# A change to a kernel

A Trainium2 kernel in Tile. Each change is traced through the code before it is run; then its result is given, and at the end why.

## The kernel

This version passes the check below.

~~~python
import math
from contextlib import ExitStack, nullcontext
import concourse.bass as bass
import concourse.tile as tile
from concourse import mybir
from concourse._compat import with_exitstack
F32 = mybir.dt.float32
I32 = mybir.dt.int32
AF = mybir.ActivationFunctionType
ALU = mybir.AluOpType
AX = mybir.AxisListType
PSUM = bass.MemoryType.PSUM
P = 128
EPS = 1e-5
E = 8
G = 2
BK = 256
H0, DK0, DV0 = 4, 32, 64
H1, D1 = 8, 16
_COLS = {}
def _region(B, T):
    return BK + B // G * T
def _blocks(B, T):
    return B // G * T * 2 // BK + E - 1
def _layout(T):
    nc_ = T // P
    at = 0
    for name, n in (
        ("ident", P),
        ("causal", P),
        ("cos", nc_ * 2 * H0 * (DK0 // 2)),
        ("sin", nc_ * 2 * H0 * (DK0 // 2)),
        ("dec1", 2 * H1),
        ("hm0", H0),
        ("hm1", H1),
        ("sm0", H0 * DV0),
        ("sm1", H1 * D1),
        ("gp0", 1),
        ("gp1", 1),
        ("tri", E * E),
        ("ones", P),
        ("reset", E * (nc_ + 1)),
        ("first", E),
        ("e128", E),
        ("blk", 64),
    ):
        _COLS[name] = (at, at + n)
        at += n
    return at
def _constants(B, T):
    import numpy as np
    n = _layout(T)
    c = np.zeros((P, n), np.float64)
    def col(name):
        a, b = _COLS[name]
        return c[:, a:b]
    p = np.arange(P)
    col("ident")[:] = np.eye(P)
    col("causal")[:] = p[:, None] <= p[None, :]
    g0 = 1.0 - np.exp2(-5.0 - np.arange(H0))
    lo, hi = np.log(1.0 / 512.0), np.log(1.0 / 32.0)
    g1 = (1.0 - np.exp(np.linspace(lo, hi, H1))).astype(np.float32).astype(np.float64)
    half = DK0 // 2
    inv = (1.0 / np.float32(10000.0) ** (np.arange(0, DK0, 2, dtype=np.float32) / np.float32(DK0))).astype(np.float32)
    freqs = (np.arange(T, dtype=np.float32)[:, None] * inv[None, :]).astype(np.float64)
    f = freqs.reshape(T // P, P, half).transpose(1, 0, 2)[:, :, None, None, :]
    d = np.stack([g0[None, :] ** (p[:, None] + 1) * DK0**-0.5, g0[None, :] ** -(p[:, None] + 1.0)], 1)
    d = d[:, None, :, :, None]
    col("cos")[:] = (np.cos(f) * d).reshape(P, -1)
    col("sin")[:] = (np.sin(f) * d).reshape(P, -1)
    col("dec1")[:] = np.stack([g1[None, :] ** (p[:, None] + 1), g1[None, :] ** -(p[:, None] + 1.0)], 1).reshape(P, -1)
    h0, h1 = p // DK0, p // D1
    col("hm0")[:] = h0[:, None] == np.arange(H0)[None, :]
    col("hm1")[:] = h1[:, None] == np.arange(H1)[None, :]
    col("gp0")[:] = (g0**P)[h0][:, None]
    col("gp1")[:] = (g1**P)[h1][:, None]
    col("sm0")[:] = (h0[:, None] == np.arange(H0 * DV0)[None, :] // DV0) * col("gp0")
    col("sm1")[:] = (h1[:, None] == np.arange(H1 * D1)[None, :] // D1) * col("gp1")
    e = np.arange(E)
    col("tri")[:] = (e[None, :] < e[:, None]).astype(np.float64).reshape(1, -1)
    col("ones")[:] = 1.0
    r = np.ones((E, T // P + 1))
    r[:, 0] = 0.0
    col("reset")[:] = r.reshape(1, -1)
    col("first")[:] = e * _region(B, T) + BK - 1.0
    col("e128")[:] = e * float(P)
    col("blk")[:] = BK * np.arange(64.0)
    return c.astype(np.float32)
@with_exitstack
def two_layers(
    ctx: ExitStack,
    tc: tile.TileContext,
    x: bass.AP,
    w_in0: bass.AP,
    w_o0: bass.AP,
    gnw0: bass.AP,
    router0: bass.AP,
    ex0: bass.AP,
    w_in1: bass.AP,
    w1: bass.AP,
    w2: bass.AP,
    gnw1: bass.AP,
    gnb1: bass.AP,
    router1: bass.AP,
    ex1: bass.AP,
    consts: bass.AP,
    out: bass.AP,
):
    nc = tc.nc
    B, T, D = x.shape
    C = T // P
    assert D == P and T == 512
    NF0, NF1 = ex0.shape[1] // (3 * P), ex1.shape[1] // (3 * P)
    HV0 = H0 * DV0
    GB = B // G
    RS, NBLK = _region(B, T), _blocks(B, T)
    J = BK // P
    wp = ctx.enter_context(tc.tile_pool(name="wp", bufs=1))
    dp = ctx.enter_context(tc.tile_pool(name="dp", bufs=1, space=bass.MemoryType.DRAM))
    xp = ctx.enter_context(tc.tile_pool(name="xp", bufs=2))
    ap = ctx.enter_context(tc.tile_pool(name="ap", bufs=2))
    sp = ctx.enter_context(tc.tile_pool(name="sp", bufs=2))
    gp = ctx.enter_context(tc.tile_pool(name="gp", bufs=2))
    bp = ctx.enter_context(tc.tile_pool(name="bp", bufs=3))
    fp = ctx.enter_context(tc.tile_pool(name="fp", bufs=3))
    ps_g = ctx.enter_context(tc.tile_pool(name="ps_g", bufs=2, space=PSUM))
    ps_u = ctx.enter_context(tc.tile_pool(name="ps_u", bufs=2, space=PSUM))
    ps_o = ctx.enter_context(tc.tile_pool(name="ps_o", bufs=1, space=PSUM))
    ps_a = ctx.enter_context(tc.tile_pool(name="ps_a", bufs=3, space=PSUM))
    def load_x(b):
        t = xp.tile([P, C, D], F32, tag="x0", name=f"x0_{b}")
        nc.sync.dma_start(out=t, in_=x[b].rearrange("(c p) d -> p c d", p=P))
        return t
    x_next = load_x(0)
    cs = wp.tile([P, consts.shape[1]], F32, name="cs")
    nc.scalar.dma_start(out=cs, in_=consts)
    def const(name):
        a, b = _COLS[name]
        return cs[:, a:b]
    def loaded(name, src, shape):
        t = wp.tile(shape, F32, name=name)
        nc.sync.dma_start(out=t, in_=src)
        return t
    w_in0_sb = loaded("w_in0_sb", w_in0, [P, w_in0.shape[1]])
    w_o0_sb = loaded("w_o0_sb", w_o0.rearrange("(j p) d -> p j d", p=P), [P, HV0 // P, D])
    gnw0_sb = loaded("gnw0_sb", gnw0, [P, 1])
    router0_sb = loaded("router0_sb", router0, [P, E])
    w_in1_sb = loaded("w_in1_sb", w_in1, [P, w_in1.shape[1]])
    w1_sb = loaded("w1_sb", w1, [P, D])
    w2_sb = loaded("w2_sb", w2, [P, D])
    gnw1_sb = loaded("gnw1_sb", gnw1, [P, 1])
    gnb1_sb = loaded("gnb1_sb", gnb1, [P, 1])
    router1_sb = loaded("router1_sb", router1, [P, E])
    nhalf = wp.tile([P, C * H1], F32, name="nhalf")
    nc.gpsimd.memset(nhalf, -0.5)
    ident = const("ident")
    causal = const("causal")
    cos = const("cos").rearrange("p (c g i) -> p c g i", c=C, i=DK0 // 2)
    sin = const("sin").rearrange("p (c g i) -> p c g i", c=C, i=DK0 // 2)
    zeros = wp.tile([P, J, D], F32, name="zeros")
    nc.gpsimd.memset(zeros, 0.0)
    rows_in, rows_out = {}, {}
    for l in range(2):
        for g in range(G):
            t = dp.tile([E * RS, D], F32, name=f"rin_{l}_{g}")
            for e in range(E):
                nc.sync.dma_start(
                    out=t[e * RS : e * RS + BK, :].rearrange("(j p) d -> p j d", p=P), in_=zeros
                )
            rows_in[l, g] = t
            rows_out[l, g] = dp.tile([NBLK * BK, D], F32, name=f"rout_{l}_{g}")
    nc.vector.tensor_scalar(w_o0_sb, w_o0_sb, gnw0_sb, None, ALU.mult)
    def psum_a(name):
        return ps_a.tile([P, 512], F32, tag="psa", name=name)
    def transposed(src, name, tag, bufs=2):
        pt = psum_a(f"pt_{name}")
        for c in range(C):
            nc.tensor.transpose(pt[:, bass.ts(c, P)], src[:, c, :], ident)
        t = xp.tile([P, T], F32, bufs=bufs, tag=tag, name=name)
        nc.scalar.copy(t, pt)
        return t
    def inv_std(var, shape, scale, name):
        n = shape[1]
        for k in shape[2:]:
            n *= k
        ve = sp.tile([P, n], F32, tag=f"ve{n}", name=f"ve_{name}")
        nc.gpsimd.tensor_scalar(ve, var, scale, EPS, ALU.mult, ALU.add)
        rs = sp.tile([P, n], F32, tag=f"rs{n}", name=f"rs_{name}")
        nc.gpsimd.tensor_tensor(rs, ve, nhalf[:, :n], ALU.pow)
        return rs
    def layernorm(r, name, tag, bufs=2):
        stats = sp.tile([P, C, nc.vector.BN_STATS_DIM], F32, tag="stats", name=f"st_{name}")
        mv = sp.tile([P, C, nc.vector.BN_AGGR_DIM], F32, tag="mv", name=f"mv_{name}")
        for c in range(C):
            nc.vector.bn_stats(stats[:, c, :], r[:, c, :])
        for c in range(C):
            nc.vector.bn_aggr(mv[:, c, :], stats[:, c, :])
        rs = inv_std(mv[:, :, 1], [P, C], 1.0, name)
        y = xp.tile([P, C, D], F32, tag=tag, name=name, bufs=bufs)
        for c in range(C):
            nc.vector.tensor_scalar(
                y[:, c, :], r[:, c, :], mv[:, c, 0:1], rs[:, c : c + 1], ALU.subtract, ALU.mult
            )
        return y
    class Group:
        def __init__(self, l, g):
            self.name = f"{l}_{g}"
            self.rows, self.results = rows_in[l, g], rows_out[l, g]
            self.mm = gp.tile([P, GB, 2, C, E], F32, tag="mm", name=f"mm_{self.name}")
            self.slot = gp.tile([P, GB, 2, C], F32, tag="slot", name=f"slot_{self.name}")
            self.w = gp.tile([P, GB, 2, C], F32, tag="gw", name=f"gw_{self.name}")
            self.place = gp.tile([P, GB * 2 * C], I32, tag="place", name=f"place_{self.name}")
            self.blocks = gp.tile([1, 2 * NBLK], I32, tag="blocks", name=f"blocks_{self.name}")
            self.used = const("first")
    def route(b, xt, xT, router, softmax_first, group, name):
        S = [P, C, E]
        k = b % GB
        mm = group.mm[:, k]
        pl = psum_a(f"pl_{name}")
        for c in range(C):
            nc.tensor.matmul(
                pl[:, c * E : (c + 1) * E], xT[:, bass.ts(c, P)], router, start=True, stop=True
            )
        lg = sp.tile(S, F32, tag="lg", name=f"lg_{name}")
        nc.vector.tensor_copy(lg, pl[:, : C * E].rearrange("p (c e) -> p c e", e=E))
        yield
        big = [P, C, E, E]
        lj = lg[:, :, None, :].to_broadcast(big)
        le = lg[:, :, :, None].to_broadcast(big)
        gt = sp.tile(big, F32, tag="gt", name=f"gt_{name}")
        eq = sp.tile(big, F32, tag="eq", name=f"eq_{name}")
        nc.vector.tensor_tensor(gt, lj, le, ALU.is_gt)
        nc.vector.tensor_tensor(eq, lj, le, ALU.is_equal)
        tri = const("tri")[:, None, :].to_broadcast([P, C, E * E])
        flat = eq.rearrange("p c e j -> p c (e j)")
        nc.vector.tensor_tensor(flat, flat, tri, ALU.mult)
        nc.vector.tensor_tensor(gt, gt, eq, ALU.add)
        rank = sp.tile(S, F32, tag="rank", name=f"rank_{name}")
        nc.vector.tensor_reduce(rank, gt, AX.X, ALU.add)
        yield
        ms = sp.tile(S, F32, tag="ms", name=f"ms_{name}")
        nc.vector.tensor_scalar(ms, rank, 2.0, None, ALU.is_lt)
        pc = psum_a(f"pc_{name}")
        nc.tensor.matmul(pc[:, : C * E], causal, ms, start=True, stop=True)
        nc.tensor.matmul(
            pc[:, C * E : 2 * C * E],
            const("ones"),
            ms.rearrange("p c e -> p e c"),
            start=True,
            stop=True,
        )
        nc.vector.tensor_scalar(mm[:, 0], rank, 0.0, None, ALU.is_equal)
        nc.vector.tensor_scalar(mm[:, 1], rank, 1.0, None, ALU.is_equal)
        run = sp.tile([P, E, C + 1], F32, tag="run", name=f"run_{name}")
        nc.vector.tensor_copy(run[:, :, 0], group.used)
        nc.vector.tensor_copy(
            run[:, :, 1:], pc[:, C * E : 2 * C * E].rearrange("p (e c) -> p e c", c=C)
        )
        upto = sp.tile([P, E, C + 1], F32, tag="upto", name=f"upto_{name}")
        nc.vector.tensor_tensor_scan(
            upto.rearrange("p e c -> p (e c)"),
            const("reset"),
            run.rearrange("p e c -> p (e c)"),
            0.0,
            ALU.mult,
            ALU.add,
        )
        group.used = upto[:, :, C]
        row = sp.tile(S, F32, tag="row", name=f"row_{name}")
        nc.vector.tensor_tensor(
            row,
            pc[:, : C * E].rearrange("p (c e) -> p c e", e=E),
            upto[:, :, :C].rearrange("p e c -> p c e"),
            ALU.add,
        )
        pick = sp.tile([P, 2, C, E], F32, tag="pick", name=f"pick_{name}")
        nc.vector.tensor_tensor(
            pick.rearrange("p k c e -> p k (c e)"),
            mm.rearrange("p k c e -> p k (c e)"),
            row.rearrange("p c e -> p (c e)")[:, None, :].to_broadcast([P, 2, C * E]),
            ALU.mult,
        )
        nc.vector.tensor_reduce(group.slot[:, k], pick, AX.X, ALU.add)
        at = sp.tile([P, 2 * C], I32, tag="at", name=f"at_{name}")
        nc.vector.tensor_copy(at, group.slot[:, k].rearrange("p k c -> p (k c)"))
        for i in range(2):
            for c in range(C):
                n = i * C + c
                put = nc.gpsimd.indirect_dma_start(
                    out=group.rows,
                    out_offset=bass.IndirectOffsetOnAxis(ap=at[:, n : n + 1], axis=0),
                    in_=xt[:, c, :],
                    in_offset=None,
                )
                tc.add_to_no_dep_group(f"rows_{group.name}", put.ins)
                tc.declare_no_dep(put.ins, group=f"rows_{group.name}", reason="other rows")
        yield
        v1 = sp.tile([P, C], F32, tag="v1", name=f"v1_{name}")
        nc.vector.tensor_reduce(v1, lg, AX.X, ALU.max)
        z = sp.tile(S, F32, tag="z", name=f"z_{name}")
        nc.vector.tensor_tensor(z, lg, v1[:, :, None].to_broadcast(S), ALU.subtract)
        yield
        sec = sp.tile(S, F32, tag="sec", name=f"sec_{name}")
        if softmax_first:
            th = sp.tile(S, F32, tag="th", name=f"th_{name}")
            nc.scalar.activation(th, z, AF.Tanh, scale=0.5)
            den = sp.tile(S, F32, tag="den", name=f"den_{name}")
            nc.vector.tensor_scalar(den, th, -1.0, 1.0, ALU.mult, ALU.add)
            rec = sp.tile(S, F32, tag="rec", name=f"rec_{name}")
            nc.vector.reciprocal(rec, den)
            ex = sp.tile(S, F32, tag="ex", name=f"ex_{name}")
            nc.vector.scalar_tensor_tensor(ex, th, 1.0, rec, ALU.add, ALU.mult)
            total = sp.tile([P, C], F32, tag="total", name=f"total_{name}")
            nc.vector.tensor_reduce(total, ex, AX.X, ALU.add)
            rtot = sp.tile([P, C], F32, tag="rtot", name=f"rtot_{name}")
            nc.vector.reciprocal(rtot, total)
            yield
            nc.vector.tensor_tensor(sec, ex, mm[:, 1], ALU.mult)
            e2 = sp.tile([P, C], F32, tag="e2", name=f"e2_{name}")
            nc.vector.tensor_reduce(e2, sec, AX.X, ALU.add)
            dif = sp.tile([P, C], F32, tag="dif", name=f"dif_{name}")
            nc.vector.scalar_tensor_tensor(dif, e2, -1.0, rtot, ALU.add, ALU.mult)
        else:
            nc.vector.tensor_tensor(sec, z, mm[:, 1], ALU.mult)
            dif = sp.tile([P, C], F32, tag="dif", name=f"dif_{name}")
            nc.vector.tensor_reduce(dif, sec, AX.X, ALU.add)
        td = sp.tile([P, C], F32, tag="td", name=f"td_{name}")
        nc.scalar.activation(td, dif, AF.Tanh, scale=0.5)
        yield
        nc.vector.tensor_scalar(group.w[:, k, 0], td, -0.5, 0.5, ALU.mult, ALU.add)
        nc.vector.tensor_scalar(group.w[:, k, 1], td, 0.5, 0.5, ALU.mult, ALU.add)
    def sort(group):
        n = group.name
        first, blk = const("first"), const("blk")
        count = sp.tile([P, E], F32, tag="count", name=f"count_{n}")
        nc.vector.tensor_tensor(count, group.used, first, ALU.subtract)
        most = GB * T // BK
        some = [P, E, most]
        gt = sp.tile(some, F32, bufs=1, tag="gtn", name=f"gtn_{n}")
        nc.vector.tensor_tensor(
            gt,
            count[:, :, None].to_broadcast(some),
            blk[:, None, :most].to_broadcast(some),
            ALU.is_gt,
        )
        size = sp.tile([P, E], F32, tag="size", name=f"size_{n}")
        nc.vector.tensor_reduce(size, gt, AX.X, ALU.add)
        nc.vector.tensor_scalar(size, size, float(BK), None, ALU.mult)
        end = sp.tile([P, E], F32, tag="end", name=f"end_{n}")
        nc.vector.tensor_tensor_scan(end, const("ones")[:, :E], size, 0.0, ALU.mult, ALU.add)
        begin = sp.tile([P, E], F32, tag="begin", name=f"begin_{n}")
        nc.vector.tensor_tensor(begin, end, size, ALU.subtract)
        all_ = [1, NBLK, E]
        def over(v):
            return v[:1, None, :].to_broadcast(all_)
        at = blk[:1, :NBLK, None].to_broadcast(all_)
        mine = sp.tile(all_, F32, bufs=1, tag="mine", name=f"mine_{n}")
        nc.vector.tensor_tensor(mine, at, over(begin), ALU.is_ge)
        less = sp.tile(all_, F32, bufs=1, tag="less", name=f"less_{n}")
        nc.vector.tensor_tensor(less, at, over(end), ALU.is_lt)
        nc.vector.tensor_tensor(mine, mine, less, ALU.mult)
        start = sp.tile(all_, F32, bufs=1, tag="start", name=f"start_{n}")
        nc.vector.tensor_tensor(start, at, over(begin), ALU.subtract)
        top = sp.tile([P, E], F32, tag="top", name=f"top_{n}")
        nc.vector.tensor_scalar(top, count, float(-BK), None, ALU.add)
        nc.vector.tensor_tensor(start, start, over(top), ALU.min)
        nc.vector.tensor_tensor(start, start, over(first), ALU.add)
        nc.vector.tensor_scalar(start, start, 1.0, None, ALU.add)
        nc.vector.tensor_tensor(start, start, mine, ALU.mult)
        bt = sp.tile([1, 2, NBLK], F32, bufs=1, tag="bt", name=f"bt_{n}")
        nc.vector.tensor_reduce(bt[:, 0], start, AX.X, ALU.add)
        nc.vector.tensor_tensor(mine, mine, over(const("e128")), ALU.mult)
        nc.vector.tensor_reduce(bt[:, 1], mine, AX.X, ALU.add)
        nc.vector.tensor_copy(group.blocks, bt.rearrange("p k n -> p (k n)"))
        yield
        R = GB * 2 * C
        each = [P, R, E]
        def wide(v):
            return v[:, None, :].to_broadcast(each)
        shift = sp.tile([P, E], F32, tag="shift", name=f"shift_{n}")
        nc.vector.scalar_tensor_tensor(shift, begin, -1.0, first, ALU.add, ALU.subtract)
        from_ = sp.tile([P, E], F32, tag="from", name=f"from_{n}")
        nc.vector.scalar_tensor_tensor(from_, size, float(1 - BK), first, ALU.add, ALU.add)
        late = sp.tile([P, E], F32, tag="late", name=f"late_{n}")
        nc.vector.tensor_tensor(late, size, count, ALU.subtract)
        slot = group.slot.rearrange("p b k c -> p (b k c)")
        mm = group.mm.rearrange("p b k c e -> p (b k c) e")
        pos = sp.tile(each, F32, bufs=1, tag="pos", name=f"pos_{n}")
        nc.vector.tensor_tensor(pos, slot[:, :, None].to_broadcast(each), wide(from_), ALU.is_ge)
        nc.vector.tensor_tensor(pos, pos, wide(late), ALU.mult)
        nc.vector.tensor_tensor(pos, pos, wide(shift), ALU.add)
        nc.vector.tensor_tensor(pos, pos, mm, ALU.mult)
        add = sp.tile([P, R], F32, bufs=1, tag="addp", name=f"addp_{n}")
        nc.vector.tensor_reduce(add, pos, AX.X, ALU.add)
        nc.vector.tensor_tensor(group.place, add, slot, ALU.add)
        yield
    def retention(H, dv, q_k_v, sm, gp, hm, result, name):
        hv = H * dv
        HB = 512 // P
        state = None
        for c in range(C):
            qk, v = q_k_v(c)
            yield
            pq = psum_a(f"pq_{name}_{c}")
            for j in range(2):
                nc.tensor.transpose(pq[:, bass.ts(j, P)], qk[:, bass.ts(j, P)], ident)
            qkT = ap.tile([P, 2, P], F32, tag="qkT", name=f"qkT_{name}_{c}")
            nc.scalar.copy(qkT.rearrange("p a t -> p (a t)"), pq[:, : 2 * P])
            qm = ap.tile([P, H, P], F32, tag="qm", name=f"qm_{name}_{c}")
            shape = [P, H, P]
            nc.vector.tensor_tensor(
                qm,
                qkT[:, 0, None, :].to_broadcast(shape),
                hm[:, :, None].to_broadcast(shape),
                ALU.mult,
            )
            yield
            scT = ap.tile([P, H, P], F32, tag="scT", name=f"scT_{name}_{c}")
            for i in range(H // HB):
                psc = psum_a(f"psc_{name}_{c}_{i}").rearrange("p (h t) -> p h t", t=P)
                nc.tensor.matmul(
                    psc, qkT[:, 1, :], qm[:, i * HB : (i + 1) * HB, :], start=True, stop=True
                )
                nc.vector.tensor_tensor(
                    scT[:, i * HB : (i + 1) * HB, :],
                    psc,
                    causal[:, None, :].to_broadcast([P, HB, P]),
                    ALU.mult,
                )
            yield
            po = psum_a(f"po_{name}_{c}")
            if state is not None:
                nc.tensor.matmul(po[:, :hv], qkT[:, 0, :], state, start=True, stop=False)
            for h in range(H):
                nc.tensor.matmul(
                    po[:, h * dv : (h + 1) * dv],
                    scT[:, h, :],
                    v[:, h * dv : (h + 1) * dv],
                    start=state is None,
                    stop=state is None or h == H - 1,
                )
            result(c, po[:, :hv])
            if c + 1 < C:
                pk = psum_a(f"pk_{name}_{c}")
                nc.tensor.matmul(pk[:, :hv], qk[:, P : 2 * P], v, start=True, stop=True)
                new = ap.tile([P, hv], F32, tag=f"state{H}", name=f"state_{name}_{c}")
                nc.vector.tensor_tensor(new, pk[:, :hv], sm, ALU.mult)
                if state is not None:
                    both = ap.tile([P, hv], F32, tag=f"state{H}b", name=f"stateb_{name}_{c}")
                    nc.vector.scalar_tensor_tensor(both, state, gp, new, ALU.mult, ALU.add)
                    new = both
                state = new
            yield
    def attention0(b, xt, group):
        n = f"a0_{b}"
        xT = transposed(xt, f"xT_{n}", "xT0", 1)
        yield
        og = ap.tile([P, C, HV0], F32, bufs=1, tag="og", name=f"og_{n}")
        ss = sp.tile([P, C, H0], F32, tag="ss", name=f"ss_{n}")
        gates = {}
        def q_k_v(c):
            lhsT = xT[:, bass.ts(c, P)]
            pa = psum_a(f"pa_{n}_{c}")
            nc.tensor.matmul(pa, lhsT, w_in0_sb[:, :512], start=True, stop=True)
            pb = psum_a(f"pb_{n}_{c}")
            nc.tensor.matmul(pb[:, :HV0], lhsT, w_in0_sb[:, 512:], start=True, stop=True)
            half = DK0 // 2
            shape = [P, 2 * H0, 2, half]
            src = pa[:, : 2 * P].rearrange("p (g s i) -> p g s i", s=2, i=half)
            qa = ap.tile(shape, F32, bufs=1, tag="qa", name=f"qa_{n}_{c}")
            qb = ap.tile(shape, F32, bufs=1, tag="qb", name=f"qb_{n}_{c}")
            nc.vector.tensor_tensor(qa, src, cos[:, c, :, None, :].to_broadcast(shape), ALU.mult)
            nc.vector.tensor_tensor(qb, src, sin[:, c, :, None, :].to_broadcast(shape), ALU.mult)
            v = ap.tile([P, HV0], F32, tag="v0", name=f"v_{n}_{c}")
            nc.scalar.copy(v, pa[:, 2 * P :])
            qk = ap.tile([P, 2 * P], F32, tag="qk0", name=f"qk_{n}_{c}")
            dst = qk.rearrange("p (g s i) -> p g s i", s=2, i=half)
            nc.gpsimd.tensor_tensor(dst[:, :, 0, :], qa[:, :, 0, :], qb[:, :, 1, :], ALU.subtract)
            nc.gpsimd.tensor_tensor(dst[:, :, 1, :], qa[:, :, 1, :], qb[:, :, 0, :], ALU.add)
            sg = ap.tile([P, HV0], F32, tag="sg0", name=f"sg_{n}_{c}")
            nc.scalar.activation(sg, pb[:, :HV0], AF.Silu)
            gates[c] = sg
            return qk, v
        def result(c, po):
            sq = ap.tile([P, H0, DV0], F32, bufs=1, tag="sq0", name=f"sq_{n}_{c}")
            nc.scalar.activation(sq.rearrange("p h e -> p (h e)"), po, AF.Square)
            nc.vector.tensor_reduce(ss[:, c, :], sq, AX.X, ALU.add)
            nc.vector.tensor_tensor(og[:, c, :], po, gates.pop(c), ALU.mult)
        yield from retention(H0, DV0, q_k_v, const("sm0"), const("gp0"), const("hm0"), result, n)
        rs = inv_std(ss.rearrange("p c h -> p (c h)"), [P, C * H0], 1.0 / DV0, n)
        heads = og.rearrange("p c (h e) -> p (c h) e", e=DV0)
        nc.vector.tensor_tensor(
            heads, heads, rs[:, :, None].to_broadcast([P, C * H0, DV0]), ALU.mult
        )
        yield
        onT = []
        for j in range(HV0 // P):
            pt = psum_a(f"pon_{n}_{j}")
            for c in range(C):
                nc.tensor.transpose(pt[:, bass.ts(c, P)], og[:, c, bass.ts(j, P)], ident)
            t = ap.tile([P, T], F32, bufs=1, tag=f"onT{j}", name=f"onT_{n}_{j}")
            nc.scalar.copy(t, pt)
            onT.append(t)
            yield
        py = psum_a(f"py_{n}")
        for c in range(C):
            for j, t in enumerate(onT):
                nc.tensor.matmul(
                    py[:, bass.ts(c, P)],
                    t[:, bass.ts(c, P)],
                    w_o0_sb[:, j, :],
                    start=j == 0,
                    stop=j == len(onT) - 1,
                )
        r = ap.tile([P, C, D], F32, bufs=1, tag="r", name=f"r_{n}")
        nc.vector.tensor_tensor(r, py.rearrange("p (c d) -> p c d", d=D), xt, ALU.add)
        yield
        x1 = layernorm(r, f"x1_{b}", "xr", B + 2)
        yield
        x1T = transposed(x1, f"x1T_{b}", "x1T")
        yield
        yield from route(b, x1, x1T, router0_sb, True, group, f"f0_{b}")
        return x1
    def attention1(b, xt, group):
        n = f"a1_{b}"
        xT = transposed(xt, f"xT_{n}", "x2T", 1)
        yield
        pg = psum_a(f"pg_{n}")
        nc.tensor.matmul(pg, w1_sb, xT, start=True, stop=True)
        sg = ap.tile([P, T], F32, bufs=1, tag="sg1", name=f"sg_{n}")
        nc.scalar.activation(sg, pg, AF.Silu)
        yield
        o = ap.tile([P, C * H1, D1], F32, bufs=1, tag="o1", name=f"o_{n}")
        def q_k_v(c):
            pa = psum_a(f"pa_{n}_{c}")
            nc.tensor.matmul(
                pa[:, : 3 * P], xT[:, bass.ts(c, P)], w_in1_sb, start=True, stop=True
            )
            qk = ap.tile([P, 2 * P], F32, tag="qk1", name=f"qk_{n}_{c}")
            shape = [P, 2 * H1, D1]
            nc.vector.tensor_tensor(
                qk.rearrange("p (g i) -> p g i", i=D1),
                pa[:, : 2 * P].rearrange("p (g i) -> p g i", i=D1),
                const("dec1")[:, :, None].to_broadcast(shape),
                ALU.mult,
            )
            v = ap.tile([P, D], F32, tag="v1", name=f"v_{n}_{c}")
            nc.scalar.copy(v, pa[:, 2 * P : 3 * P])
            return qk, v
        def result(c, po):
            nc.scalar.copy(o[:, c * H1 : (c + 1) * H1, :].rearrange("p h e -> p (h e)"), po)
        yield from retention(H1, D1, q_k_v, const("sm1"), const("gp1"), const("hm1"), result, n)
        G = C * H1
        shape = [P, G, D1]
        su = sp.tile([P, G], F32, tag="su", name=f"su_{n}")
        nc.vector.tensor_reduce(su, o, AX.X, ALU.add)
        mu = sp.tile([P, G], F32, tag="mu", name=f"mu_{n}")
        nc.vector.tensor_scalar(mu, su, 1.0 / D1, None, ALU.mult)
        nc.vector.tensor_tensor(o, o, mu[:, :, None].to_broadcast(shape), ALU.subtract)
        sq = ap.tile(shape, F32, bufs=1, tag="sq1", name=f"sq_{n}")
        nc.scalar.activation(sq, o, AF.Square)
        va = sp.tile([P, G], F32, tag="va", name=f"va_{n}")
        nc.vector.tensor_reduce(va, sq, AX.X, ALU.add)
        yield
        rs = inv_std(va, [P, G], 1.0 / D1, n)
        nc.vector.tensor_tensor(o, o, rs[:, :, None].to_broadcast(shape), ALU.mult)
        ret = o.rearrange("p (c h) e -> p c (h e)", c=C)
        yield
        pt = psum_a(f"pret_{n}")
        for c in range(C):
            nc.tensor.transpose(pt[:, bass.ts(c, P)], ret[:, c, :], ident)
        rT = ap.tile([P, T], F32, bufs=1, tag="rT", name=f"rT_{n}")
        nc.vector.tensor_scalar(rT, pt, gnw1_sb, gnb1_sb, ALU.mult, ALU.add)
        nc.gpsimd.tensor_tensor(rT, rT, sg, ALU.add)
        yield
        py = psum_a(f"py_{n}")
        for c in range(C):
            nc.tensor.matmul(
                py[:, bass.ts(c, P)], rT[:, bass.ts(c, P)], w2_sb, start=True, stop=True
            )
        r = ap.tile([P, C, D], F32, bufs=1, tag="r", name=f"r_{n}")
        nc.vector.tensor_tensor(r, py.rearrange("p (c d) -> p c d", d=D), xt, ALU.add)
        yield
        x3 = layernorm(r, f"x3_{b}", "xr", B + 2)
        yield
        x3T = transposed(x3, f"x3T_{b}", "x3T")
        yield
        yield from route(b, x3, x3T, router1_sb, False, group, f"f1_{b}")
        return x3
    def experts(group, ex, nf):
        F = nf * P
        U = 512 // BK
        def down(i, w, h):
            py = ps_o.tile([P, J, D], F32, tag="pso", name=f"py_{group.name}_{i}")
            for j in range(J):
                for f in range(nf):
                    nc.tensor.matmul(
                        py[:, j, :],
                        h[:, f, bass.ts(j, P)],
                        w[:, 2 * F + f * P : 2 * F + (f + 1) * P],
                        start=f == 0,
                        stop=f == nf - 1,
                    )
            yb = bp.tile([P, J, D], F32, tag="yb", name=f"yb_{group.name}_{i}")
            nc.scalar.copy(yb, py)
            nc.sync.dma_start(
                out=group.results[bass.ts(i, BK), :].rearrange("(j p) d -> p j d", p=P), in_=yb
            )
        held = None
        for i in range(NBLK):
            n = f"{group.name}_{i}"
            with tc.issue_after(loads[-2].ins) if len(loads) > 1 else nullcontext():
                row = nc.sync.value_load(
                    group.blocks[:1, i : i + 1], min_val=0, max_val=E * RS - BK
                )
                wrow = nc.sync.value_load(
                    group.blocks[:1, NBLK + i : NBLK + i + 1], min_val=0, max_val=(E - 1) * P
                )
            w = bp.tile([P, 3 * F], F32, tag="w", name=f"w_{n}")
            nc.sync.dma_start(out=w, in_=ex[bass.ds(wrow, P), :])
            xb = bp.tile([P, J, D], F32, tag="xb", name=f"xb_{n}")
            load = nc.sync.dma_start(
                out=xb, in_=group.rows[bass.ds(row, BK), :].rearrange("(j p) d -> p j d", p=P)
            )
            loads.append(load)
            pt = psum_a(f"pt_{n}")
            for j in range(J):
                nc.tensor.transpose(pt[:, bass.ts(j, P)], xb[:, j, :], ident)
            xbT = bp.tile([P, BK], F32, tag="xbT", name=f"xbT_{n}")
            nc.vector.tensor_copy(xbT, pt[:, :BK])
            h = bp.tile([P, nf, BK], F32, tag="h", name=f"h_{n}")
            for u in range(nf // U):
                pg = ps_g.tile([P, U, BK], F32, tag="psg", name=f"pg_{n}_{u}")
                pu = ps_u.tile([P, U, BK], F32, tag="psu", name=f"pu_{n}_{u}")
                for v in range(U):
                    f = u * U + v
                    nc.tensor.matmul(pg[:, v, :], w[:, bass.ts(f, P)], xbT, start=True, stop=True)
                for v in range(U):
                    f = u * U + v
                    nc.tensor.matmul(
                        pu[:, v, :], w[:, F + f * P : F + (f + 1) * P], xbT, start=True, stop=True
                    )
                sg = bp.tile([P, U, BK], F32, tag="sg", name=f"sg_{n}_{u}")
                nc.scalar.activation(sg, pg, AF.Silu)
                nc.vector.tensor_tensor(h[:, u * U : (u + 1) * U, :], sg, pu, ALU.mult)
                yield
            if held is not None:
                down(*held)
            held = (i, w, h)
            yield
        down(*held)
        yield
    def combined(b, xt, group, name, tag):
        k = b % GB
        y = ap.tile([P, 2, C, D], F32, tag="yg", name=f"yg_{name}")
        for i in range(2):
            for c in range(C):
                n = (k * 2 + i) * C + c
                nc.gpsimd.indirect_dma_start(
                    out=y[:, i, c, :],
                    out_offset=None,
                    in_=group.results,
                    in_offset=bass.IndirectOffsetOnAxis(ap=group.place[:, n : n + 1], axis=0),
                )
        yield
        flat = y.rearrange("p k c d -> p (k c) d")
        w = group.w[:, k].rearrange("p k c -> p (k c)")
        nc.vector.tensor_tensor(
            flat, flat, w[:, :, None].to_broadcast([P, 2 * C, D]), ALU.mult
        )
        r = fp.tile([P, C, D], F32, bufs=2, tag="rf", name=f"r_{name}")
        nc.vector.tensor_tensor(r, y[:, 0], xt, ALU.add)
        nc.vector.tensor_tensor(r, r, y[:, 1], ALU.add)
        yield
        return layernorm(r, f"y_{name}", tag)
    def store(b, y):
        nc.sync.dma_start(out=out[b].rearrange("(c p) d -> p c d", p=P), in_=y)
    groups = {}
    loads = []
    x1s, x3s = {}, {}
    def layer0(g):
        nonlocal x_next
        group = groups[0, g] = Group(0, g)
        for b in range(g * GB, (g + 1) * GB):
            xt = x_next
            if b + 1 < B:
                x_next = load_x(b + 1)
            x1s[b] = yield from attention0(b, xt, group)
        yield from sort(group)
    def layer1(g):
        group = groups[1, g] = Group(1, g)
        for b in range(g * GB, (g + 1) * GB):
            x2 = yield from combined(b, x1s.pop(b), groups[0, g], f"c0_{b}", "x2")
            x3s[b] = yield from attention1(b, x2, group)
        yield from sort(group)
    def final(g):
        for b in range(g * GB, (g + 1) * GB):
            y = yield from combined(b, x3s.pop(b), groups[1, g], f"c1_{b}", "x2")
            store(b, y)
            yield
    def streams(r):
        if r < G:
            yield layer0(r)
        if 0 <= r - G < G:
            yield layer1(r - G)
        if 0 <= r - G - 2 < G:
            yield final(r - G - 2)
        if 0 <= r - 1 < G:
            yield experts(groups[0, r - 1], ex0, NF0)
        if 0 <= r - 1 - G < G:
            yield experts(groups[1, r - 1 - G], ex1, NF1)
    for r in range(2 * G + 2):
        live = list(streams(r))
        while live:
            live = [s for s in live if next(s, live) is not live]
_OUT = "out_dram"
def kernel(**inputs):
    import numpy as np
    import concourse.bacc as bacc
    from concourse.bass_utils import run_bass_kernel_spmd
    a = {k: np.asarray(v) for k, v in inputs.items()}
    def c(v):
        return np.ascontiguousarray(v)
    def blocks(w):
        full = np.zeros((H1 * D1, H1 * D1), w.dtype)
        for h in range(H1):
            full[h * D1 : (h + 1) * D1, h * D1 : (h + 1) * D1] = w[h]
        return full
    def experts(gating, up, down):
        n, f, d = down.shape
        down = down.reshape(n, f // P, P, d).transpose(0, 2, 1, 3).reshape(n, P, f // P * d)
        return np.concatenate([gating, up, down], axis=2).reshape(n * P, -1)
    x = a["L0_attn_x"]
    B, T, D = x.shape
    arrays = {
        "x": c(x),
        "w_in0": c(
            np.concatenate(
                [a["L0_attn_Wq"].T, a["L0_attn_Wk"].T, a["L0_attn_Wv"].T, a["L0_attn_Wg"].T], axis=1
            )
        ),
        "w_o0": c(a["L0_attn_Wo"].T),
        "gnw0": c(np.concatenate([a["L0_attn_g_norm_w"]] * (P // DV0))[:, None]),
        "router0": c(a["L0_ffn_router_kernel_DE"]),
        "ex0": c(
            experts(
                a["L0_ffn_kernel_gating_EDF"],
                a["L0_ffn_kernel_up_EDF"],
                a["L0_ffn_kernel_down_EFD"],
            )
        ),
        "w_in1": c(
            np.concatenate(
                [blocks(a["L1_attn_Wq"]), blocks(a["L1_attn_Wk"]), blocks(a["L1_attn_Wv"])], axis=1
            )
        ),
        "w1": c(a["L1_attn_W1"]),
        "w2": c(a["L1_attn_W2"]),
        "gnw1": c(a["L1_attn_gn_w"][:, None]),
        "gnb1": c(a["L1_attn_gn_b"][:, None]),
        "router1": c(a["L1_ffn_Wg"]),
        "ex1": c(experts(a["L1_ffn_W1"], a["L1_ffn_W3"], a["L1_ffn_W2"])),
        "consts": _constants(B, T),
    }
    arrays = {f"in_{k}_dram": v for k, v in arrays.items()}
    nc = bacc.Bacc("TRN2", target_bir_lowering=False, num_devices=1)
    args = [
        nc.dram_tensor(k, v.shape, mybir.dt.from_np(v.dtype), kind="ExternalInput").ap()
        for k, v in arrays.items()
    ]
    args.append(nc.dram_tensor(_OUT, (B, T, D), F32, kind="ExternalOutput").ap())
    with tile.TileContext(nc) as tc:
        two_layers(tc, *args)
    r = run_bass_kernel_spmd(nc, [arrays], core_ids=[0])
    return r.results[0][_OUT]
~~~

## The check

Each version is built for the chip and then run in the instruction-level simulator with its race detector on. The run must end, and the outputs must be finite and agree with the reference within bounds. A version can fail by a data race, a semaphore race, a deadlock, NaN or inf, wrong values, a read of memory that it has not written, or a refusal by the build. The simulator fills memory that was never written with NaN and refuses most reads of bytes that still belong to an earlier tile. Tile gives a tile its slot at its first write; tiles of one tag take their slots in the order in which the code first writes them, while other ready work may be reordered; a deadlock over slots is found when the kernel is built.

## Change 1, to the kernel above

~~~diff
--- before.py
+++ after.py
@@ -131,7 +131,6 @@
         t = xp.tile([P, C, D], F32, tag="x0", name=f"x0_{b}")
         nc.sync.dma_start(out=t, in_=x[b].rearrange("(c p) d -> p c d", p=P))
         return t
-    x_next = load_x(0)
     cs = wp.tile([P, consts.shape[1]], F32, name="cs")
     nc.scalar.dma_start(out=cs, in_=consts)
     def const(name):
@@ -443,19 +442,19 @@
             if c + 1 < C:
                 pk = psum_a(f"pk_{name}_{c}")
                 nc.tensor.matmul(pk[:, :hv], qk[:, P : 2 * P], v, start=True, stop=True)
-                new = ap.tile([P, hv], F32, tag=f"state{H}", name=f"state_{name}_{c}")
+                new = ap.tile([P, hv], F32, bufs=4, tag=f"state{H}", name=f"state_{name}_{c}")
                 nc.vector.tensor_tensor(new, pk[:, :hv], sm, ALU.mult)
                 if state is not None:
-                    both = ap.tile([P, hv], F32, tag=f"state{H}b", name=f"stateb_{name}_{c}")
+                    both = ap.tile([P, hv], F32, bufs=4, tag=f"state{H}b", name=f"stateb_{name}_{c}")
                     nc.vector.scalar_tensor_tensor(both, state, gp, new, ALU.mult, ALU.add)
                     new = both
                 state = new
             yield
     def attention0(b, xt, group):
         n = f"a0_{b}"
-        xT = transposed(xt, f"xT_{n}", "xT0", 1)
-        yield
-        og = ap.tile([P, C, HV0], F32, bufs=1, tag="og", name=f"og_{n}")
+        xT = transposed(xt, f"xT_{n}", "xT0")
+        yield
+        og = ap.tile([P, C, HV0], F32, tag="og", name=f"og_{n}")
         ss = sp.tile([P, C, H0], F32, tag="ss", name=f"ss_{n}")
         gates = {}
         def q_k_v(c):
@@ -517,20 +516,20 @@
         yield
         x1 = layernorm(r, f"x1_{b}", "xr", B + 2)
         yield
-        x1T = transposed(x1, f"x1T_{b}", "x1T")
+        x1T = transposed(x1, f"x1T_{b}", "xlT")
         yield
         yield from route(b, x1, x1T, router0_sb, True, group, f"f0_{b}")
         return x1
     def attention1(b, xt, group):
         n = f"a1_{b}"
-        xT = transposed(xt, f"xT_{n}", "x2T", 1)
+        xT = transposed(xt, f"xT_{n}", "xT0")
         yield
         pg = psum_a(f"pg_{n}")
         nc.tensor.matmul(pg, w1_sb, xT, start=True, stop=True)
-        sg = ap.tile([P, T], F32, bufs=1, tag="sg1", name=f"sg_{n}")
+        sg = ap.tile([P, T], F32, tag="sg1", name=f"sg_{n}")
         nc.scalar.activation(sg, pg, AF.Silu)
         yield
-        o = ap.tile([P, C * H1, D1], F32, bufs=1, tag="o1", name=f"o_{n}")
+        o = ap.tile([P, C * H1, D1], F32, tag="o1", name=f"o_{n}")
         def q_k_v(c):
             pa = psum_a(f"pa_{n}_{c}")
             nc.tensor.matmul(
@@ -583,7 +582,7 @@
         yield
         x3 = layernorm(r, f"x3_{b}", "xr", B + 2)
         yield
-        x3T = transposed(x3, f"x3T_{b}", "x3T")
+        x3T = transposed(x3, f"x3T_{b}", "xlT")
         yield
         yield from route(b, x3, x3T, router1_sb, False, group, f"f1_{b}")
         return x3
@@ -601,7 +600,7 @@
                         start=f == 0,
                         stop=f == nf - 1,
                     )
-            yb = bp.tile([P, J, D], F32, tag="yb", name=f"yb_{group.name}_{i}")
+            yb = bp.tile([P, J, D], F32, bufs=2, tag="yb", name=f"yb_{group.name}_{i}")
             nc.scalar.copy(yb, py)
             nc.sync.dma_start(
                 out=group.results[bass.ts(i, BK), :].rearrange("(j p) d -> p j d", p=P), in_=yb
@@ -616,7 +615,7 @@
                 wrow = nc.sync.value_load(
                     group.blocks[:1, NBLK + i : NBLK + i + 1], min_val=0, max_val=(E - 1) * P
                 )
-            w = bp.tile([P, 3 * F], F32, tag="w", name=f"w_{n}")
+            w = bp.tile([P, 3 * F], F32, bufs=3, tag="w", name=f"w_{n}")
             nc.sync.dma_start(out=w, in_=ex[bass.ds(wrow, P), :])
             xb = bp.tile([P, J, D], F32, tag="xb", name=f"xb_{n}")
             load = nc.sync.dma_start(
@@ -626,9 +625,9 @@
             pt = psum_a(f"pt_{n}")
             for j in range(J):
                 nc.tensor.transpose(pt[:, bass.ts(j, P)], xb[:, j, :], ident)
-            xbT = bp.tile([P, BK], F32, tag="xbT", name=f"xbT_{n}")
+            xbT = bp.tile([P, BK], F32, bufs=2, tag="xbT", name=f"xbT_{n}")
             nc.vector.tensor_copy(xbT, pt[:, :BK])
-            h = bp.tile([P, nf, BK], F32, tag="h", name=f"h_{n}")
+            h = bp.tile([P, nf, BK], F32, bufs=2, tag="h", name=f"h_{n}")
             for u in range(nf // U):
                 pg = ps_g.tile([P, U, BK], F32, tag="psg", name=f"pg_{n}_{u}")
                 pu = ps_u.tile([P, U, BK], F32, tag="psu", name=f"pu_{n}_{u}")
@@ -640,7 +639,7 @@
                     nc.tensor.matmul(
                         pu[:, v, :], w[:, F + f * P : F + (f + 1) * P], xbT, start=True, stop=True
                     )
-                sg = bp.tile([P, U, BK], F32, tag="sg", name=f"sg_{n}_{u}")
+                sg = bp.tile([P, U, BK], F32, bufs=2, tag="sg", name=f"sg_{n}_{u}")
                 nc.scalar.activation(sg, pg, AF.Silu)
                 nc.vector.tensor_tensor(h[:, u * U : (u + 1) * U, :], sg, pu, ALU.mult)
                 yield
@@ -668,7 +667,7 @@
         nc.vector.tensor_tensor(
             flat, flat, w[:, :, None].to_broadcast([P, 2 * C, D]), ALU.mult
         )
-        r = fp.tile([P, C, D], F32, bufs=2, tag="rf", name=f"r_{name}")
+        r = fp.tile([P, C, D], F32, bufs=1, tag="rf", name=f"r_{name}")
         nc.vector.tensor_tensor(r, y[:, 0], xt, ALU.add)
         nc.vector.tensor_tensor(r, r, y[:, 1], ALU.add)
         yield
@@ -678,20 +677,31 @@
     groups = {}
     loads = []
     x1s, x3s = {}, {}
+    def side_by_side(*streams):
+        live = list(streams)
+        while live:
+            for s in list(live):
+                if next(s, live) is live:
+                    live.remove(s)
+                else:
+                    yield
     def layer0(g):
-        nonlocal x_next
         group = groups[0, g] = Group(0, g)
-        for b in range(g * GB, (g + 1) * GB):
-            xt = x_next
-            if b + 1 < B:
-                x_next = load_x(b + 1)
-            x1s[b] = yield from attention0(b, xt, group)
+        def some(bs):
+            for b in bs:
+                xt = load_x(b)
+                x1s[b] = yield from attention0(b, xt, group)
+        bs = range(g * GB, (g + 1) * GB)
+        yield from side_by_side(some(bs[::2]), some(bs[1::2]))
         yield from sort(group)
     def layer1(g):
         group = groups[1, g] = Group(1, g)
-        for b in range(g * GB, (g + 1) * GB):
-            x2 = yield from combined(b, x1s.pop(b), groups[0, g], f"c0_{b}", "x2")
-            x3s[b] = yield from attention1(b, x2, group)
+        def some(bs):
+            for b in bs:
+                x2 = yield from combined(b, x1s.pop(b), groups[0, g], f"c0_{b}", "x2")
+                x3s[b] = yield from attention1(b, x2, group)
+        bs = range(g * GB, (g + 1) * GB)
+        yield from side_by_side(some(bs[::2]), some(bs[1::2]))
         yield from sort(group)
     def final(g):
         for b in range(g * GB, (g + 1) * GB):
@@ -700,19 +710,23 @@
             yield
     def streams(r):
         if r < G:
-            yield layer0(r)
+            yield layer0(r), GB * S0
         if 0 <= r - G < G:
-            yield layer1(r - G)
+            yield layer1(r - G), GB * S1
         if 0 <= r - G - 2 < G:
-            yield final(r - G - 2)
+            yield final(r - G - 2), GB * 3
         if 0 <= r - 1 < G:
-            yield experts(groups[0, r - 1], ex0, NF0)
+            yield experts(groups[0, r - 1], ex0, NF0), NBLK * 2 + 1
         if 0 <= r - 1 - G < G:
-            yield experts(groups[1, r - 1 - G], ex1, NF1)
+            yield experts(groups[1, r - 1 - G], ex1, NF1), NBLK * 3 + 1
+    S0, S1 = 29.4, 31.4
     for r in range(2 * G + 2):
-        live = list(streams(r))
+        live = [[0, n, s] for s, n in streams(r)]
         while live:
-            live = [s for s in live if next(s, live) is not live]
+            s = min(live, key=lambda s: s[0] / s[1])
+            s[0] += 1
+            if next(s[2], live) is live:
+                live.remove(s)
 _OUT = "out_dram"
 def kernel(**inputs):
     import numpy as np
~~~

### Trace

1. The diff in order.
- `x_next = load_x(0)` goes; `x0` loads move into `some`.
- Tags `state{H}` and `state{H}b` get bufs=4.
- `xT0` and `og` go from 1 to 2; `x1T` and `x3T` become one tag `xlT` (2); `x2T` (1) joins `xT0` (2).
- `sg1` and `o1` go from 1 to 2.
- `yb`, `xbT`, `h`, expert `sg` go from 3 to 2; `w` stays 3; `rf` goes from 2 to 1.
- `side_by_side` interleaves the even and odd batches of a group, one segment each.
- `streams` yields (generator, length), and the outer loop picks the stream least advanced in proportion.

2. Python of the new driver. `[[0, n, s] for s, n in streams(r)]` unpacks the pairs. `S0, S1` is bound before any `streams(r)` body runs. `groups[0, r - 1]` was made in round r-1, since a round drains fully. The sentinel `next(s[2], live) is live` works, as the generators yield None. `live.remove(s)` finds its own list by identity or unequal generators. `nonlocal x_next` has no remaining reader. Closed.

3. Space. From `NBLK * 2 + 1` and `NBLK * 3 + 1`, nf is 2 and 4. 29 yields per batch plus 2 in `sort` and the final `next`, against 29.4, suggests GB near 8, B near 16. PSUM stays 2+2+1+3 = 8 banks. SBUF at B=16, bytes per partition: wp about 16,000; xp 4096·4 + 18·2048 = 53,248; ap about 77,800; sp about 17,700; gp about 6,300; bp 18432+3072+2048+2048+8192+4096 = 37,888; fp 2048. That is near 211,000, against about 208 KiB usable by the Trainium skill's SBUF page. It fits with about 1,800 bytes to spare.

4. Does the shared cursor `group.used` break? `route` copies it into `run` and sets `group.used = upto[:, :, C]` with no yield between. Order for one group: b=0 reads `first` and writes upto_0; b=1 reads upto_0 and writes upto_1; b=2 reads upto_1 and writes upto_2 in the slot of upto_0, whose last reader was b=1. `sort` reads the last one before its first yield, after `side_by_side` has drained. Rows stay distinct, so the no-dep group on the puts still covers other rows only.

5. Tiles held across a yield, one per stream. `x0`, `xT0`, `og`, `ss`, `qk0`, `v0`, `sg0`, `qk1`, `v1` of `ap`, `qkT`, `qm`, `scT`, `lg`, `rank`, `z`, `ex`, `rtot`, `td`, `va`, `o1`, `sg1`, `yg`, `x2` and `xlT` each hold one per stream: 2 live, 2 slots. `qa`, `qb`, `sq0`, `sq1`, `gt` and `eq` begin and end in one segment. `state4`: at c=1 state_0 and new_1 live, 2 per stream, 4 slots. `state4b`: at c=2 both_1 and both_2, again 4. Layer 0 runs in rounds 0 and 1 and layer 1 in rounds 2 and 3, so merged tags `xT0` and `xlT` never see both.

6. What of the tags left at 1: `onT0`, `onT1`, `r`, `rT`? In code order stream A writes onT0_A and yields; stream B then writes onT0_B, while A reads onT0_A only at `py`. Two are live for one slot. Does this deadlock? The copy into onT0_B must wait for A's `py` matmuls. The `psa` order is pon_A_0, pon_B_0, pon_A_1, pon_B_1, py_A, py_B, over 3 banks.
- pon_A_0 is copied out and freed.
- pon_B_0 takes a bank and keeps it, its copy waiting.
- pon_A_1 takes a bank, is copied into onT1_A and freed.
- pon_B_1 takes a bank and keeps it.
- py_A takes the third bank. Both inputs are ready, so it runs; onT0_A and onT1_A are released, and both B copies proceed.
Two banks blocked and one free: just enough, given that a waiting copy does not stop other ready work.

7. Can an expert `pt_{n}` falling between them take that third bank for good? It leaves by `tensor_copy(xbT, ...)`. With xbT at 2, that needs the gate and up matmuls of block i-2, which need `psg`, `psu`, `sg`, and `h`. h_i needs `down(i-2)`, which the code issues in iteration i-1 and which uses only `pso` and `yb`. None of these waits on stream B. `h` live count: `held` plus the new one, 2 of 2. `w` holds 2 of 3. The bank returns and py_A gets it by code order.

8. `r`: r_A is written, then r_B wants the slot before A's `layernorm` in code. py_B keeps one bank; A's layernorm needs no `psa` tile and takes `stats`, `mv` and an `xr` slot. It runs, r_A frees, r_B follows. `rT`: pret_B keeps one bank, py_A takes another, rT_A is released. Both close. Since every wait here is for an access Tile tracks, the slot wait also orders the reuse.

9. `rf` at 1: rf_A, rf_B, LN_A, LN_B in code. rf_B waits for LN_A, whose `x2` slot was freed by the previous pair's residual add. yg_B stays held meanwhile, and LN_A needs no `yg`. Closed.

10. Group tiles with bufs=2: `gw`. In layer1(0), w_1_0 is first written at the end of `route` for b=0, while w_0_0 is still to be read for b=2 to 7 and w_0_1 for the next group. Three are live for 2 slots. td_0 and td_1 wait with it. The readers are the multiplies in `combined(2)` to `combined(7)`, the first two needing yg_2 and yg_3, whose slots come from yg_0 and yg_1, freed by the finished `rf` adds; from `combined(5)` on they also need `x2` slots freed by residual adds, which come before `route`. No `td` is on that path. w_0_0 is released, then w_1_0 is written. `mm` and `slot` of group 0_0 ended in its `sort`; `place` is rewritten only in `sort(1_0)`, after every gather. `blocks_0_0` ended with its experts in round 1.

11. `xr` has B+2 = 18 slots. In layer1(0), once both gathers' adds have read x1_0 and x1_1, x1_2..x1_15 plus x3_0, x3_1 make 16. Closed.

12. Data across rounds: experts(0,g) runs in round g+1, layer1(g) in g+2; experts(1,g) in g+3, final(g) in g+4. Each results tensor is fully written in code before any gather is traced. `loads` grows in one expert stream per round, and `issue_after(loads[-2].ins)` points only backwards. `load_x(b)` waits for an `x0` slot whose last reader is a past residual add. No new operand type or engine appears in the diff.

13. Weighing: the only tight points are the single-slot tags shared by two interleaved streams. The riskiest new access is `nc.scalar.copy(t, pt)` into onT0_B; it closes because `ps_a` has bufs=3 and py_A gets the third bank. The remaining doubt is whether some scheduling order uses up that margin. The forecast is a pass.

Verdict before the run: it passes the check (chance of passing: 83 in 100).

### Result

The version passed the check. It also gave the right result on a Trainium2 chip.

## Why change 1 passed

A near version deadlocked:

~~~text
DeadlockException: Deadlock detected!
Tile x0_2_780 (needed by I-781, InstDMACopy from kernel.py::132) is waiting for a slot of tag 'x0' of pool 'xp' (bufs=2); all of that tag's slots are held by x0_0_162, x0_1_171.
Tile xT_a0_1_178 (needed by I-179, InstTensorCopy from kernel.py::179) is waiting for a slot of tag 'xT0' of pool 'xp' (bufs=1); all of that tag's slots are held by xT_a0_0_169.
If the tiles on a line above must be live at the same time, raise bufs= for their tag or give some of them another tag.
  line 787, in kernel: with tile.TileContext(nc) as tc:
~~~

From that version to this one (the hunks that bear on the fault; 10 others are left out):

~~~diff
--- before.py
+++ after.py
@@ -443,8 +443,8 @@
                 pk = psum_a(f"pk_{name}_{c}")
                 nc.tensor.matmul(pk[:, :hv], qk[:, P : 2 * P], v, start=True, stop=True)
-                new = ap.tile([P, hv], F32, tag=f"state{H}", name=f"state_{name}_{c}")
+                new = ap.tile([P, hv], F32, bufs=4, tag=f"state{H}", name=f"state_{name}_{c}")
                 nc.vector.tensor_tensor(new, pk[:, :hv], sm, ALU.mult)
                 if state is not None:
-                    both = ap.tile([P, hv], F32, tag=f"state{H}b", name=f"stateb_{name}_{c}")
+                    both = ap.tile([P, hv], F32, bufs=4, tag=f"state{H}b", name=f"stateb_{name}_{c}")
                     nc.vector.scalar_tensor_tensor(both, state, gp, new, ALU.mult, ALU.add)
                     new = both
@@ -453,7 +453,7 @@
     def attention0(b, xt, group):
         n = f"a0_{b}"
-        xT = transposed(xt, f"xT_{n}", "xT0", 1)
-        yield
-        og = ap.tile([P, C, HV0], F32, bufs=1, tag="og", name=f"og_{n}")
+        xT = transposed(xt, f"xT_{n}", "xT0")
+        yield
+        og = ap.tile([P, C, HV0], F32, tag="og", name=f"og_{n}")
         ss = sp.tile([P, C, H0], F32, tag="ss", name=f"ss_{n}")
         gates = {}
~~~

`side_by_side` keeps two batches of one group in flight, so a tile that lives across yields can need a slot per batch. In the near version `transposed(xt, f"xT_{n}", "xT0", 1)` gave one. The message says xT_a0_1_178 waits for xT_a0_0_169.

The first batch reads its `xT` in `q_k_v(c)` for c = 0 to 3. Batch 1's `pa` and `pb` for c = 0 come in code before batch 0's `pa` for c = 1 and use the same `psa` tag. Tiles of one tag are first written in code order, so batch 0 cannot finish reading until batch 1 has an `xT`, whose only slot batch 0 holds. The wait of x0_2_780 on x0_0_162 and x0_1_171 is likely a consequence. The deciding rules are the stated slot rules, with the code's order.

This version calls `transposed(xt, f"xT_{n}", "xT0")`, whose default is `bufs=2`, and gives `og` the pool's two. `state{H}` and `state{H}b` get `bufs=4`; with two, batch 0's `new` at c = 1 would find both `state4` slots held by the two c = 0 states (not run alone). `onT0`, `onT1`, `r` and `rT` can stay at one: their last reads need at most a free `psa` bank and slots that do not wait for the other batch's tile of that tag. In the passing kernel batches ran one after another, which protected the single slots.

The trace in hindsight. The forecast was right. Step 13's summary is too narrow, since it calls the single-slot tags the only tight points while step 10 finds three `gw` tiles live for two slots. Step 5 decided it: one tile per stream for `xT0` and `og`, "2 live, 2 slots". It only counts, and does not show the cycle through the `psa` order that one `xT0` slot causes. Steps 6 to 8 close the tags left at one, with two `psa` banks blocked out of three. Recounted: 29 yields per batch in layer 0, 31 in layer 1, and 37,888 bytes for `bp`. Step 3's B near 16 is an inference from the stream lengths, since the shapes are not printed. The pass settles step 13's doubt about the scheduler's order for this build, and bears out step 3's conclusion that the tiles fit, though not its exact total.

To carry over. When sequential streams over shared pool tags become interleaved, check each tag whose tile lives across a yield: it needs a slot per stream, unless its holder's last read needs nothing that waits for the waiting stream's tile of that tag: no tile that the tag order puts behind a first write held up by it, and no slot that it keeps from coming free.
